# A change to a kernel

A Trainium2 kernel in raw Bass. Each change is traced through the code before it is run; then its result is given, and at the end why.

## The inputs

From the reference program:

~~~python
kernel_name = 'mk_recurrent_d2_jaxref_r8_7bb7ac'
~~~

The reference program's inputs, by name, type and shape:

~~~text
L0_attn_x: float32 [2, 1024, 128]
L0_attn_Wqkv: float32 [128, 384]
L0_attn_bqkv: float32 [384]
L0_attn_Wproj: float32 [128, 128]
L0_attn_bproj: float32 [128]
L0_ffn_norm_gamma: float32 [128]
L0_ffn_slot_norm_gamma: float32 [128]
L0_ffn_slot_embeds: float32 [8, 64, 128]
L0_ffn_w1: float32 [8, 128, 512]
L0_ffn_b1: float32 [8, 512]
L0_ffn_w2: float32 [8, 512, 128]
L0_ffn_b2: float32 [8, 128]
L1_attn_w_qkv: float32 [384, 128]
L1_attn_b_qkv: float32 [384]
L1_attn_w_out: float32 [128, 128]
L1_attn_b_out: float32 [128]
L1_ffn_wg: float32 [128, 16]
L1_ffn_bg: float32 [16]
L1_ffn_w1: float32 [16, 128, 32]
L1_ffn_b1: float32 [16, 32]
L1_ffn_w2: float32 [16, 32, 128]
L1_ffn_b2: float32 [16, 128]
L1_ffn_gamma: float32 [128]
L1_ffn_beta: float32 [128]
~~~

## The kernel

This version passes the check below. Parts that the changes do not touch are left out, as marked.

~~~python
from contextlib import ExitStack
import concourse.bass as bass
import numpy as np
# ... lines 4 to 9 stand in the diff
AX = mybir.AxisListType
P = 128
B, T, E = 2, 1024, 128
NT = B * T // P
TB = T // P
H, D = 16, 8
HG = 4
# ... lines 17 to 31 stand in the diff
LN_EPS = 1e-5
NE0, SL0, HID0 = 8, 64, 512
# ... lines 34 to 43 left out
UNITS, STEP = [], []
for half in range(2):
    first = 4 * half
# ... lines 47 to 50 left out
    STEP.append((len(UNITS), 4, half, [first], (0,)))
    UNITS += [[(first, h, q, 512, 0)] for h in range(HG)]
# ... lines 53 to 59 stand in the diff
HALF_END = [max(n for n in range(NS) if STEP[n][2] == half) for half in range(2)]
PATTERN = [[(i, 0, 512)] for i in (4, 5, 6, 7)] + [
# ... lines 62 to 64 left out
NM = 2 * len(PATTERN)
def place(step, head, j):
    first, count = STEP[step][0], STEP[step][1]
    for u in range(first, first + count):
        for piece in UNITS[u]:
            if piece[0] == j and piece[1] == head:
                return u, piece
# ... lines 72 to 78 stand in the diff
    "xT": (0.46, "A", (("ACT", 0.6),)), "v": (0.9, "A", (("ACT", 0.6),)), "qk": (0.88, "D", (("DVE", 2.25),)),
    "xrT": (0.46, "A", (("ACT", 0.6),)), "embT": (0.46, "A", (("ACT", 0.6),)),
# ... lines 81 to 87 left out
    "stat": (0, "", (("DVE", 2.8),)), "embstat": (0, "", (("DVE", 9.5),)),
    "emb": (0, "", (("POOL", 6.0),)),
# ... lines 90 to 100 stand in the diff
def cost(what):
    kind, arg = what[0], what[1:]
# ... lines 103 to 116 left out
def needs(what):
    kind, arg = what[0], what[1:]
    L, c = (arg + (0, 0))[:2]
# ... lines 120 to 124 left out
    if kind == "norm":
        return [("root", L, c)]
# ... lines 127 to 142 stand in the diff
        return [("norm", 0, L, 3)]
    if kind == "xrT":
# ... lines 145 to 204 left out
        return [("z", L, 3)]
    if kind == "lnroot":
# ... lines 207 to 235 stand in the diff
    if kind == "out":
        return [("pvout", n, u)] + ([("heads",) + divmod(n // GB - 1, 2)] if n >= GB else [])
# ... lines 238 to 249 left out
def streams():
    made = []
    for L in range(2):
# ... lines 253 to 259 stand in the diff
    made.append([("lt", u) for u in range(B * NB0)])
    made.append([("diag", u) for u in range(B * NB0)])
    made.append([w for u in range(B * NB0) for w in (("disp", u, 0), ("disp", u, 1), ("slot", u, 0), ("slot", u, 1))])
# ... lines 263 to 272 left out
        w for k in range(ROUNDS) for w in (("count", k), ("total", k))] + [("limit",), ("offs",)])
    made.append([("hid1", c, f) for c in range(4) for f in range(FC1)])
# ... lines 275 to 281 stand in the diff
    made.append([("mask", n, s) for n in groups for s in range(NS) if STEP[s][4]])
    made.append([("pv", n, s) for n in groups for s in range(NS)])
# ... lines 284 to 290 left out
def schedule():
    rows = streams()
    price, tail, users, follows = {}, {}, {}, {}
    for row in rows:
        for k, what in enumerate(row):
            price[what] = cost(what)
            follows[what] = row[k + 1] if k + 1 < len(row) else None
            for w in needs(what):
                users.setdefault(w, []).append(what)
# ... lines 300 to 305 stand in the diff
        if follows[what]:
            ends.append(max([pe] + [us for _, us in takers]) + tail[follows[what]])
        return max(ends, default=0.0)
    stack = list(price)
    while stack:
        what = stack[-1]
        left = [w for w in users.get(what, []) + [follows[what]] * bool(follows[what]) if w not in tail]
        if left:
            stack += left
# ... lines 315 to 321 stand in the diff
    waiting = [row[::-1] for row in rows]
    tiling, burst = None, None
    while any(waiting):
        ready = []
        for row in waiting:
            if not row or any(w not in done for w in needs(row[-1])):
                continue
            what = row[-1]
            kind = what[0]
# ... lines 331 to 342 stand in the diff
            placed = max(idle, key=lambda r: tail[r[1]])
# ... lines 344 to 350 stand in the diff
        kind = what[0]
        pe, ring, takers = price[what]
# ... lines 353 to 357 left out
        for engine, us in takers:
# ... lines 359 to 363 left out
        done[what] = end
        if kind in GELU:
# ... lines 366 to 368 left out
CELL, UNIT, NTH = {}, {}, {}
for what in ORDER:
    if cost(what)[1] == "A":
        CELL[what] = len(CELL)
    elif cost(what)[1] == "D":
        UNIT[what] = len(UNIT)
    NTH[what] = 1 + sum(w[0] == what[0] for w in NTH)
def summed(n, step):
    return n * NS + step + 1
def refine(eng, own, src, guess, work):
    for _ in range(3):
        own.link(eng.tensor_tensor(work, guess, guess, ALU.mult))
        own.link(eng.tensor_tensor(work, work, src, ALU.mult))
        own.link(eng.tensor_scalar(work, work, -0.5, 1.5, ALU.mult, ALU.add))
        own.link(eng.tensor_tensor(guess, guess, work, ALU.mult))
def normalise(eng, src, dst, mv, scale, tiles):
    for t in tiles:
        last = eng.tensor_scalar(dst[:, t, :], src[:, t, :], mv[:, t, 0:1], scale[:, t:t + 1], ALU.subtract, ALU.mult)
    return last
class Chain:
    def __init__(self, eng, sem):
        self.eng, self.sem, self.n = eng, sem, 0
    def link(self, ins):
        self.n += 1
        ins.then_inc(self.sem, 1)
        self.eng.wait_ge(self.sem, self.n)
def wait(eng, sem, value):
    if not isinstance(value, int) or value > 0:
        eng.wait_ge(sem, value)
def block_kernel(nc, a, out):
    ctx = ExitStack()
    with ctx:
        def sb(name, shape, dt=F32):
# ... lines 402 to 409 stand in the diff
        rot = sb("rot", [P, 2, T])
        gate = sb("gate", [P, NT, E])
        ident = sb("ident", [P, P])
        identb = sb("identb", [P, P], BF16)
        maskq = sb("maskq", [P, P], BF16)
        stat = sb("stat", [P, 7, 16])
        root = sb("root", [P, 2, 3, NT])
# ... lines 417 to 422 left out
        wv = sb("wv", [P, E])
        wp = sb("wp", [P, E])
# ... lines 425 to 438 stand in the diff
        attT = sb("attT", [P, 2, BANK])
        outT = sb("outT", [P, 2, BANK])
# ... lines 441 to 448 stand in the diff
        pick = sb("pick", [P, 4])
# ... lines 450 to 456 stand in the diff
        slotsT = F[:, 6144:7168].rearrange("p (b c) -> p b c", b=B)
        semb = F[:, 7168:7680].rearrange("p (k d) -> p k d", k=NB0)
        semT = F[:, 7680:8192]
# ... lines 460 to 473 left out
        before = F[:, 4480:4608]
# ... lines 475 to 486 left out
        ps = ctx.enter_context(nc.psum_tensor("ps", [P, 8, BANK], F32))
        def bank(n):
            return ps[:, n, :]
# ... lines 490 to 493 left out
        s_xin = [sem(f"x_in{c}") for c in range(4)]
        s_ident, s_masks, s_rot = sem("identity_in"), sem("masks_in"), sem("rotation_in")
        s_wA, s_wB, s_bv = sem("projection_weights"), sem("output_weights"), sem("value_bias")
        s_emb_in, s_f0 = sem("slots_in"), sem("soft_weights")
        s_we = [sem(f"expert_weights{s}") for s in range(4)]
        s_f1 = sem("routed_weights")
        s_pad, s_ones = sem("value_padding"), sem("key_ones")
        s_units_full = sem("units_full")
        s_units_read = [sem(f"units_read{s}") for s in range(2)]
# ... lines 503 to 514 stand in the diff
        s_logit, s_es, s_route, s_count = sem("logits"), sem("logit_exps"), sem("route"), sem("count")
        s_limit, s_taken, s_lnstat, s_ln = sem("limit"), sem("taken"), sem("z_moments"), sem("z_scaled")
        s_dve, s_pool = sem("vector_own"), sem("pool_own")
        s_out = sem("out_stored")
        block = ctx.enter_context(nc.Block())
        @block.sync
        def _(sp):
# ... lines 522 to 527 left out
            sp.dma_start(semb, a["slot_emb"]).then_inc(s_emb_in, 16)
            sp.dma_start(gam0[:, :, :], a["gam0"]).then_inc(s_f0, 16)
            sp.dma_start(b1c[:, :, :], a["b1_0"]).then_inc(s_f0, 16)
            sp.dma_start(b2b, a["b2_0"]).then_inc(s_f0, 16)
            for what in ORDER:
                kind, arg = what[0], what[1:]
                if kind == "store":
                    L, c = arg
                    b, half = divmod(c, 2)
# ... lines 537 to 575 stand in the diff
                        sp.wait_ge(s_cells_full, CELL["slot", B * NB0 - 1, 1] + 1)
                    else:
                        sp.wait_ge(s_units_full, UNIT["eo", (e - 4) // 2] + 1)
                    sp.dma_start(w1s[:, e % 4, :], a["w1_0"][:, e, :]).then_inc(s_we[e % 4], 16)
                    sp.dma_start(w2s[:, e % 4], a["w2_0"][:, e]).then_inc(s_we[e % 4], 16)
                elif kind == "ldwA":
                    last = UNIT["qk", 0, 3, 1]
                    sp.wait_ge(s_units_read[last % 2], last // 2 + 1)
# ... lines 584 to 590 left out
                elif kind == "ldf1":
                    sp.wait_ge(s_cells_read, CELL["mix", NT - 1] + 1)
                    for dst, name in ((wg, "wg"), (bgb, "bgb"), (rw1, "rw1"), (rw2, "rw2"), (rb1, "rb1"), (rb2, "rb2"),
                                      (gam1, "gam1"), (bet1, "bet1"), (blocksum, "blocksum"), (before, "before"),
                                      (rank, "rank"), (steps, "steps"), (spread, "spread")):
                        sp.dma_start(dst, a[name]).then_inc(s_f1, 16)
                elif kind == "res":
                    c, = arg
                    b, half = divmod(c, 2)
                    sp.wait_ge(s_added, NTH["add", 1, c])
                    sp.dma_start(out[b, half * BANK:half * BANK + BANK, :].rearrange("(i p) e -> p i e", p=P),
                                 x[:, 4 * c:4 * c + 4, :]).then_inc(s_out, 16)
            sp.wait_ge(s_out, 64)
        @block.gpsimd
# ... lines 605 to 638 stand in the diff
                    refine(pool, own, *(eroot[:, n, :] for n in range(3)))
                    for k in range(NB0):
                        last = pool.tensor_scalar(semb[:, k, :], semb[:, k, :], eroot[:, 1, k:k + 1], None, ALU.mult)
                    own.link(last)
                    pool.tensor_tensor(semb, semb, gam0[:, 1:2, :].to_broadcast([P, NB0, E]), ALU.mult).then_inc(s_emb, 1)
                elif kind == "xr":
# ... lines 645 to 647 left out
                    pool.wait_ge(s_norm, NTH["norm", 0, c, 3])
                    for t in range(4 * c, 4 * c + 4):
                        last = pool.tensor_scalar(xr[:, t, :], xn[:, t, :], root[:, 1, 1, t:t + 1], None, ALU.mult)
# ... lines 651 to 663 stand in the diff
                    slot = first % RING
                    pool.wait_ge(s_cells_read, CELL["exp", n, first + number - 1] + 1)
# ... lines 666 to 668 left out
                                                  channel_multiplier=-1)
                    last.then_inc(s_masked, 1)
# ... lines 671 to 680 stand in the diff
                    if L or b:
                        pool.wait_ge(s_cells_full, CELL[("attT",) + divmod(4 * L + 2 * b - 1, 4)] + 1)
                    pool.tensor_tensor(att[:, :, :, :], raw[:, :, :, :, 0:D].rearrange("p i g h c -> p (i g h) c"),
                                       rden[:, :, :, :].rearrange("p i g h -> p (i g h)").unsqueeze(2).to_broadcast(
                                           [P, TB * GB * HG, D]), ALU.mult).then_inc(s_heads, 1)
# ... lines 686 to 709 left out
        def _(act):
# ... lines 711 to 714 left out
            for what in ORDER:
                kind, arg = what[0], what[1:]
                at = 4 + CELL.get(what, 0) % 3
                pair = 2 * (UNIT.get(what, 0) % 2)
                if kind in ("xT", "xrT"):
                    c = arg[-1]
                    act.wait_ge(s_cells_full, CELL[what] + 1)
                    act.activation(xnT[:, BANK * c:BANK * c + BANK], bank(at), ACT.Copy).then_inc(s_cells_read, 1)
# ... lines 723 to 745 stand in the diff
                    act.activation(dispT[:, u % 2, :], two_banks(pair).rearrange("p n c -> p (n c)"), ACT.Exp,
                                   bias=stat[:, 2, u:u + 1], accum_out=stat[:, 3, u:u + 1]
                                   ).then_inc(s_units_read[pair // 2], 1)
                elif kind == "disp":
                    u, half = arg
                    act.wait_ge(s_cells_full, CELL[what] + 1)
                    act.activation(disp[:, u % 2, 4 * half:4 * half + 4, :].rearrange("p i c -> p (i c)"), bank(at), ACT.Copy
                                   ).then_inc(s_cells_read, 1)
                elif kind == "slot":
                    b, k = divmod(arg[0], NB0)
                    first = P * k + SL0 * arg[1]
# ... lines 757 to 800 left out
                elif kind == "hid1":
# ... lines 802 to 805 left out
                    act.activation(rhid[:, FC1 * (c % 2) + f, :], bank(at), ACT.Gelu, bias=rb1[:, f:f + 1]
                                   ).then_inc(s_cells_read, 1)
                elif kind == "exp":
                    n, u = arg
                    act.wait_ge(s_cells_full, CELL[what] + 1)
                    if n * NU + u >= RING:
                        act.wait_ge(s_pv, summed_steps(n * NU + u - RING))
                    act.activation(probs[:, u % RING, :], bank(at), ACT.Exp, scale=SCALE).then_inc(s_cells_read, 1)
                elif kind == "shift":
# ... lines 815 to 821 stand in the diff
                    n, half = arg
                    act.wait_ge(s_pv, summed(n, HALF_END[half]))
                    act.activation(outT[:, half, :], bank(7), ACT.Copy).then_inc(s_outT, 1)
                elif kind == "out":
                    n, half = arg
                    act.wait_ge(s_cells_full, CELL[what] + 1)
                    wait(act, s_heads, n // GB)
# ... lines 829 to 832 left out
        def _(dve):
# ... lines 834 to 844 left out
            def routes(part):
                logit, soft, low, pick1, pick2, tmp = sc
# ... lines 847 to 866 left out
                else:
# ... lines 868 to 873 left out
                    own.link(dve.tensor_scalar(both, both, float(B), None, ALU.mult))
# ... lines 875 to 880 stand in the diff
                unit = UNIT.get(what, 0)
                pair = 2 * (unit % 2)
                if kind == "stat":
                    L, c = arg
                    kinds, four = slice(0, 1 if L else 2), slice(4 * c, 4 * c + 4)
                    if L:
                        dve.wait_ge(s_added, NTH["add", 0, c])
# ... lines 888 to 896 left out
                elif kind == "root" and arg[0] == 0:
                    L, c = arg
                    four = slice(4 * c, 4 * c + 4)
                    dve.wait_ge(s_stat, NTH["stat", L, c])
                    refine(dve, own, *(root[:, :, n, four] for n in range(3)))
                elif kind == "norm" and arg[0] == 0:
                    L, c, k = arg
                    normalise(dve, x, xn, mv, root[:, 0, 1, :], range(4 * c + k, 4 * c + k + 1)).then_inc(s_norm, 1)
                elif kind == "qk":
                    L, c, n = arg
# ... lines 907 to 923 stand in the diff
                    own.link(dve.tensor_tensor(eroot[:, 0, :], emv[:, :, 0], emv[:, :, 0], ALU.mult))
                    own.link(dve.tensor_tensor(eroot[:, 0, :], eroot[:, 0, :], emv[:, :, 1], ALU.add))
                    own.link(dve.tensor_scalar(eroot[:, 0, :], eroot[:, 0, :], 1e-24 / E, None, ALU.max))
                    guess(eroot[:, 1, :], eroot[:, 0, :]).then_inc(s_embstat, 1)
                elif kind == "lt":
                    u, = arg
                    dve.wait_ge(s_units_full, unit + 1)
# ... lines 931 to 1035 left out
                elif kind == "max":
                    heads, pattern = 2 * (arg[1] % 2), arg[1] // 2
# ... lines 1038 to 1041 left out
                    dst = maxes[:, heads:heads + 2]
                    if pattern < 4:
                        src, dst = both, dst[:, :, 4 + pattern, 0]
                    elif pattern < 6:
                        i = 2 + 4 * (pattern - 4)
                        src, dst = both.rearrange("p h (n c) -> p h n c", n=2), dst[:, :, i:i + 2, 1]
                    else:
                        src = both.rearrange("p h (n c) -> p h n c", n=4)
                        dst = dst[:, :, 1:TB:2, 2] if pattern == 6 else dst[:, :, 4 * (pattern - 7):4 * (pattern - 7) + 4, 3]
# ... lines 1051 to 1060 left out
        def _(pe):
            def mm(out_, lhsT, rhs, first=True, last=True):
                return pe.matmul(out_, lhsT, rhs, start=first, stop=last)
            for what in ORDER:
                kind, arg = what[0], what[1:]
                cell, unit = CELL.get(what, 0), UNIT.get(what, 0)
                at, pair = 4 + cell % 3, 2 * (unit % 2)
# ... lines 1068 to 1130 left out
                elif kind == "eo":
                    k, = arg
                    pe.wait_ge(s_cells_read, CELL["hid", 2 * k + 1] + 1)
                    for b in range(B):
                        for c in range(HC0):
                            for e in (2 * k, 2 * k + 1):
                                low = SL0 * (e % 2)
# ... lines 1138 to 1200 left out
                elif kind == "hid1":
# ... lines 1202 to 1207 left out
                    last.then_inc(s_cells_full, 1)
                elif kind == "z":
                    c, k = arg
                    pe.wait_ge(s_cells_read, CELL["hid1", c, FC1 - 1] + 1)
                    b, i = divmod(4 * c + k, TB)
                    for f in range(FC1):
                        mm(quarter(pair, 0), rhid[:, FC1 * (c % 2) + f, P * k:P * k + P], rw2[:, f, :], f == 0, False)
                    q, half = divmod(i, 2)
# ... lines 1216 to 1223 stand in the diff
                            mm(bank(pair + k).rearrange("p (n c) -> p n c", n=4), identb[:, :],
# ... lines 1225 to 1254 stand in the diff
                    if diagonal:
                        pe.wait_ge(s_masked, NTH["mask", n, step])
# ... lines 1257 to 1263 stand in the diff
                    n, half = arg
                    pe.wait_ge(s_outT, 2 * n + half + 1)
                    for i in range(4):
                        last = pe.transpose(quarter(at, i), outT[:, half, P * i:P * i + P], ident[:, :])
                    last.then_inc(s_cells_full, 1)
# ... lines 1269 to 1281 left out
    row = np.arange(P)
    q, b, e = row // 32, row // 16 % 2, row % 16
    same = (b[:, None] == b) & (e[:, None] == e)
# ... lines 1285 to 1298 left out
    for L in range(2):
# ... lines 1300 to 1345 left out
~~~

## The check

Each version is built for the chip and then run in the instruction-level simulator with its race detector on. The run must end, and the outputs must be finite and agree with the reference within bounds. A version can fail by a data race, a semaphore race, a deadlock, NaN or inf, wrong values, a read of memory that it has not written, or a refusal by the build. The simulator fills memory that was never written with NaN and refuses most reads of bytes that still belong to an earlier tile. The race detector takes semaphore waits and drains, with what follows from them, as order. Queue order serves between TensorE's matmuls and transposes, except in the row-tile case below; on another engine it does not order a compute instruction's write after an earlier compute instruction's read, whatever the distance. It also counts as data races, when nothing orders them, two engines on one PSUM bank and 32-partition quadrant, reads included; two matmuls from different row tiles of one tiling mode into one bank and quadrant; and two Pool instructions in which different Q7 cores both read or both write the same 16 partitions, the cores being counted from each operand's start partition. A wait on an engine's compute instruction covers its earlier compute instructions. Most reads of SBUF or PSUM bytes last written under another tensor's name are refused, padding included.

## Change 1, to the kernel above

~~~diff
--- before.py
+++ after.py
@@ -4,6 +4,7 @@
 from concourse import mybir
 F32 = mybir.dt.float32
 BF16 = mybir.dt.bfloat16
+F32R = mybir.dt.float32r
 I32 = mybir.dt.int32
 ALU = mybir.AluOpType
 ACT = mybir.ActivationFunctionType
@@ -17,15 +18,16 @@
 GB = H // HG
 NG = B * GB
 SCALE = float(D) ** -0.5
-TERMS = 9
-KR = TERMS * D
-KM = KR + 2
-MR = 4 * D
+KR = 4 * D
+KM = KR + 3
+TILE = 64
+HALF_MASK = -(1 << 12)
 VC = D + 1
 VP = 32
-QUERY_COPIES = ((0, 0, 2), (2, 0, 3))
-KEY_COPIES = ((0, 0, 3), (3, 0, 2), (5, 1, 1), (6, 0, 1))
+QUERY_COPIES = (slice(0, 4, 2), slice(1, 4, 2))
+KEY_COPIES = (slice(0, 2), slice(2, 4))
 STORES = 16 * (len(QUERY_COPIES) + len(KEY_COPIES))
+LOADED = 3
 NEG = -1.0e30
 FLOOR = -3.0e38
 BANK = 512
@@ -53,7 +55,7 @@
     STEP.append((len(UNITS), 4, half, [first + 1, first + 3], (0, 384)))
     UNITS += [[(first + 1, h, q + 128, 384, 0), (first + 3, h, q + 384, 128, 384)] for h in range(HG)]
     STEP.append((len(UNITS), 2, half, [first + 2], (0, 256)))
-    UNITS += [[(first + 2, h, q + 256, 256, 0), (first + 2, h + 1, q + 256, 256, 256)] for h in (0, 2)]
+    UNITS += [[(first + 2, h, q + 256, 256, 0), (first + 2, h + 2, q + 256, 256, 256)] for h in range(2)]
 NU = len(UNITS)
 RING = NU // 3
 NS = len(STEP)
@@ -72,7 +74,7 @@
 def summed_steps(unit):
     n, u = divmod(unit, NU)
     return n * NS + next(k for k in range(NS) if u < STEP[k][0] + STEP[k][1]) + 1
-HOP, TILING, COLUMN, COLUMN4, LAND, SLACK = 0.2, 0.1, 0.000425, 0.0017, 4.0, 0.0
+HOP, TILING, COLUMN, COLUMN4, LAND, FIRST = 0.2, 0.1, 0.000425, 0.0017, 4.0, 3.0
 ENGINES = ("PE", "ACT", "DVE", "POOL", "SP")
 GELU = ("hid", "hid1")
 COST = {
@@ -90,11 +92,11 @@
     "diag": (0, "", (("DVE", 0.2), ("POOL", 2.0))), "rs": (0, "", (("DVE", 0.2),)), "heads": (0, "", (("DVE", 1.0), ("POOL", 2.0))),
     "routes": (0, "", (("DVE", 2.3),)), "count": (0, "", (("DVE", 1.7),)), "limit": (0, "", (("DVE", 2.2),)),
     "lnstat": (0, "", (("DVE", 2.8),)), "lnroot": (0, "", (("POOL", 2.4),)), "ln": (0, "", (("POOL", 1.6),)), "top": (0, "", (("DVE", 0.3), ("POOL", 0.5))),
-    "high": (0, "", (("ACT", 0.63),)), "middle": (0, "", (("ACT", 0.63),)), "silu": (0, "", (("ACT", 3.7),)),
+    "high": (0, "", (("DVE", 0.5),)), "silu": (0, "", (("ACT", 3.7),)),
     "es": (0, "", (("ACT", 0.4),)), "pvout": (0, "", (("ACT", 0.6),)),
-    "sum": (0, "", (("POOL", 1.27),)), "left": (0, "", (("POOL", 1.16),)), "low": (0, "", (("POOL", 1.16),)),
-    "xr": (0, "", (("POOL", 3.7),)), "vg": (0, "", (("POOL", 0.46),)), "add": (0, "", (("POOL", 2.6),)),
-    "store": (0, "", (("SP", 4.0),)), "ldmax": (0, "", (("SP", 1.3),)), "ldexp": (0, "", (("SP", 4.0),)),
+    "sum": (0, "", (("POOL", 1.27),)), "low": (0, "", (("POOL", 1.16),)),
+    "xr": (0, "", (("POOL", 3.7),)), "add": (0, "", (("POOL", 2.6),)),
+    "store": (0, "", (("SP", 2.4),)), "ld": (0, "", (("SP", 2.4),)),
     "ldw": (0, "", (("SP", 1.3),)), "ldwA": (0, "", (("SP", 2.0),)), "ldwB": (0, "", (("SP", 2.0),)),
     "ldf1": (0, "", (("SP", 8.0),)), "res": (0, "", (("SP", 0.7),)),
 }
@@ -127,16 +129,17 @@
     if kind == "xT":
         return [("norm", L, c, 3)]
     if kind == "v":
-        return [("xT", L, c)] + ([("vg", 4 * (c // 2) + 3), ("ldwA",)] if L else [])
+        return [("xT", L, c)] + ([("pv", GB * (c // 2) + GB - 1, NS - 1), ("ldwA",)] if L else [])
     if kind == "qk":
-        before = (L, c - 1) if c else (L - 1, 3)
-        return [("v", L, c)] + ([("low",) + before + (arg[2],)] if before[0] >= 0 else [])
+        before = c - 2 if c >= 2 else c + 2
+        made = [("store", L if c >= 2 else L - 1, before)] if L or c >= 2 else []
+        return [("v", L, c)] + made + ([("sum", L, c - 1, arg[2])] if c else [("sum", L - 1, 3, arg[2])] if L else [])
     if kind == "sum":
         return [("qk",) + arg]
     if kind == "high":
-        return [("sum",) + arg] + ([("store", L, c - 2)] if c >= 2 else [("store", 0, c + 2)] if L else [])
-    if kind in ("left", "middle", "low"):
-        return [({"left": "high", "middle": "left", "low": "middle"}[kind],) + arg]
+        return [("sum",) + arg]
+    if kind == "low":
+        return [("high",) + arg]
     if kind == "store":
         return [("low", L, c, 0), ("low", L, c, 1)]
     if kind == "xr":
@@ -207,29 +210,25 @@
         return [("lnstat", L)]
     if kind == "ln":
         return [("lnroot", L)]
-    if kind == "ldmax":
+    if kind == "ld":
         return [("store", n // NG, 2 * (n // GB % 2) + 1), ("store", n // NG, 2 * (n // GB % 2))] + (
-            [("max", n - 2, NM - 1)] if n >= 2 else [])
-    if kind == "ldexp":
-        return [("ldmax", n)] + ([("exp", n - 2, NU - 1)] if n >= 2 else [])
-    if kind == "vg":
-        return [("v", n // NG, 2 * (n // GB % 2) + k) for k in range(2)] + ([("pv", n - 2, NS - 1)] if n >= 2 else [])
+            [("max", n - LOADED, NM - 1), ("exp", n - LOADED, NU - 1)] if n >= LOADED else [])
     if kind == "max":
-        return [("ldmax", n)]
+        return [("ld", n)]
     if kind == "top":
-        return [("max", n, NM - 1)] + ([("shift", n - 1)] if n else [])
+        return [("max", n, NM - 1)] + ([("shift", n - 2)] if n >= 2 else [])
     if kind == "shift":
-        return [("top", n)] + ([("exp", n - 2, NU - 1)] if n >= 2 else []) + ([("exp", n - 1, 0)] if n else [])
+        return [("top", n)] + ([("exp", n - 1, 0)] if n else [])
     if kind == "exp":
         unit = n * NU + u - RING
-        return ([("shift", n), ("ldexp", n)] if u == 0 else []) + (
+        return ([("shift", n)] if u == 0 else []) + (
             [("pv",) + divmod(summed_steps(unit) - 1, NS)] if unit >= 0 else [])
     if kind == "mask":
         return [("exp", n, STEP[u][0] + STEP[u][1] - 1)]
     if kind == "pv":
         start = u in (0, HALF_END[0] + 1)
         return [("mask", n, u) if STEP[u][4] else ("exp", n, STEP[u][0] + STEP[u][1] - 1)] + (
-            [("vg", n)] if u == 0 else []) + (
+            [("v", n // NG, 2 * (n // GB % 2) + k) for k in range(2)] if u == 0 else []) + (
             [("pvout", n, 0) if u else ("pvout", n - 1, 1)] if start and (n or u) else [])
     if kind == "pvout":
         return [("pv", n, HALF_END[u])] + ([("out", n - 1, u)] if n else [])
@@ -253,7 +252,7 @@
         for c in range(4):
             made.append([("stat", L, c), ("root", L, c)] + [("norm", L, c, k) for k in range(4)] + [
                 ("xT", L, c), ("v", L, c), ("qk", L, c, 0), ("qk", L, c, 1)])
-            made += [[(kind, L, c, n) for kind in ("sum", "high", "left", "middle", "low")] for n in range(2)]
+            made += [[(kind, L, c, n) for kind in ("sum", "high", "low")] for n in range(2)]
         made.append([("store", L, c) for c in range(4)])
     made += [[("xr", c), ("xrT", c)] for c in range(4)]
     made.append([("embstat",), ("emb",), ("embT",)])
@@ -275,7 +274,7 @@
     made.append([("z", c, k) for c in range(4) for k in range(4)])
     made += [[("lnstat", c), ("lnroot", c)] + [("ln", c, k) for k in range(4)] for c in range(4)]
     groups = range(2 * NG)
-    made += [[("ldmax", n) for n in groups], [("ldexp", n) for n in groups], [("vg", n) for n in groups]]
+    made += [[("ld", n) for n in groups]]
     made.append([w for n in groups for w in [("max", n, u) for u in range(NM)] + [("top", n)]])
     made.append([("shift", n) for n in groups])
     made.append([("exp", n, u) for n in groups for u in range(NU)])
@@ -300,6 +299,8 @@
     def lasts(what):
         pe, ring, takers = price[what]
         return pe + sum(us + HOP for _, us in takers) + (LAND if takers and takers[0][0] == "SP" or what[0] == "shift" else 0.0)
+    def first(what):
+        return "PE" if price[what][0] else price[what][2][0][0]
     def behind(what):
         pe, ring, takers = price[what]
         ends = [lasts(what) + tail[w] for w in users.get(what, ())]
@@ -315,7 +316,7 @@
         else:
             tail[what] = behind(what)
             stack.pop()
-    order, done = [], {}
+    order, done, last = [], {}, {what: takers[-1][0] if takers else "PE" for what, (_, _, takers) in price.items()}
     clock = dict.fromkeys(ENGINES, 0.0)
     size = {"A": 3, "D": 2}
     rings = {"A": [0.0] * 3, "D": [0.0] * 2}
@@ -331,12 +332,14 @@
             if burst and kind != burst and (kind == "exp" or kind in GELU or kind in ("silu", "es", "lt", "lg")):
                 continue
             pe, ring, takers = price[what]
-            at = max([done[w] + HOP for w in needs(what)], default=0.0)
+            at = max([done[w] + (HOP if pe or takers[0][0] != last[w] else 0.0) for w in needs(what)], default=0.0)
+            if kind == "stat" and not what[1]:
+                at = FIRST + what[2]
             if ring:
                 at = max(at, rings[ring][-size[ring]] + HOP)
             ready.append((at, what, row))
         now = [r for r in ready if r[0] <= clock["PE"]]
-        idle = [r for r in now if not price[r[1]][0] and clock[price[r[1]][2][0][0]] <= clock["PE"] + SLACK]
+        idle = [r for r in now if not price[r[1]][0] and clock[price[r[1]][2][0][0]] <= clock["PE"]]
         turn = max(now, key=lambda r: tail[r[1]], default=None)
         fed = [r for r in now if price[r[1]][0]]
         if idle:
@@ -344,7 +347,7 @@
         elif turn:
             placed = turn if not fed or not price[turn[1]][0] else max(fed, key=lambda r: tail[r[1]])
         else:
-            placed = min(ready, key=lambda r: (r[0], -tail[r[1]]))
+            placed = min(ready, key=lambda r: (max(r[0], clock[first(r[1])]), -tail[r[1]]))
         at, what, row = placed
         row.pop()
         order.append(what)
@@ -402,8 +405,8 @@
             return ctx.enter_context(nc.sbuf_tensor(name, shape, dt))
         def sem(name):
             return ctx.enter_context(nc.semaphore(name))
-        q_dram = [nc.dram_tensor(f"q_thirds{n}", [B, 5, D, H, T], BF16, kind="Internal").ap() for n in range(2)]
-        k_dram = [nc.dram_tensor(f"k_thirds{n}", [B, 7, D, H, T], BF16, kind="Internal").ap() for n in range(2)]
+        q_dram = [nc.dram_tensor(f"q_halves{n}", [B, 4, D, H, T], F32, kind="Internal").ap() for n in range(2)]
+        k_dram = [nc.dram_tensor(f"k_halves{n}", [B, 4, D, H, T], F32, kind="Internal").ap() for n in range(2)]
         x = sb("x", [P, NT, E])
         xn = sb("xn", [P, NT, E])
         xnT = sb("xnT", [P, NT * P])
@@ -425,14 +428,11 @@
         bqk = sb("bqk", [P, 2])
         bv = sb("bv", [P, 2])
         bpb = sb("bpb", [P, E])
-        rope = sb("rope", [P, 2, 2, BANK])
-        third = sb("third", [P, 2, 2, 3, BANK], BF16)
-        qmx = sb("qmx", [P, 2, T], BF16)
-        kmx = sb("kmx", [P, 2, T], BF16)
-        qop = sb("qop", [P, 2, HG, T], BF16)
-        kop = sb("kop", [P, 2, HG, T], BF16)
+        rope = sb("rope", [P, 2, BANK])
+        halves = sb("halves", [P, 2, 2, 2, BANK])
+        qop = sb("qop", [P, LOADED, 2, T])
+        kop = sb("kop", [P, LOADED, 2, T])
         vals = sb("vals", [P, B, TB, H, VC])
-        vgrp = sb("vgrp", [P, 2, TB, HG, VP])
         probs = sb("probs", [P, RING, BANK])
         raw = sb("raw", [P, TB, GB, HG, VC])
         att = sb("att", [P, TB, GB * HG, D])
@@ -441,8 +441,8 @@
         rden = sb("rden", [P, TB, GB, HG])
         maxes = sb("maxes", [P, HG, TB, 4])
         top = sb("top", [P, 2, HG, TB])
-        shift = sb("shift", [P, 2, HG, TB], BF16)
-        shiftT = sb("shiftT", [2 * HG * TB, P], BF16)
+        shift = sb("shift", [P, 2, 2, 2, 2, TB], BF16)
+        shiftT = sb("shiftT", [2 * HG * TB, P])
         gam0 = sb("gam0", [P, 2, E])
         b1c = sb("b1c", [P, NE0, HC0])
         count = sb("count", [P, 3])
@@ -450,7 +450,7 @@
         chosen = sb("chosen", [P, 1], I32)
         tried = sb("tried", [P, 3], I32)
         need = sb("need", [P, 1])
-        F = sb("F", [P, 9984])
+        F = sb("F", [P, 9728])
         xr = F[:, 0:2048].rearrange("p (t e) -> p t e", t=NT)
         dispT = F[:, 2048:4096].rearrange("p (r t) -> p r t", r=2)
         disp = F[:, 4096:6144].rearrange("p (r i c) -> p r i c", r=2, i=TB)
@@ -503,12 +503,11 @@
         s_cells_full, s_cells_read = sem("cells_full"), sem("cells_read")
         s_stat, s_norm, s_xr = sem("row_moments"), sem("normed"), sem("soft_xr")
         s_embstat, s_emb = sem("slot_moments"), sem("soft_emb")
-        s_summed, s_high, s_left, s_middle, s_low = (sem(w) for w in ("summed", "high", "less_high", "middle", "low"))
+        s_summed, s_high, s_low = sem("summed"), sem("high"), sem("low")
         s_stored = [sem(f"stored{r}") for r in range(2)]
-        s_mload = [sem(f"max_operands{r}") for r in range(2)]
-        s_xload = [sem(f"exp_operands{r}") for r in range(2)]
-        s_shift_in = [sem(f"shift_in{r}") for r in range(2)]
-        s_vgrp, s_rowtop, s_top, s_masked, s_pv = sem("group_values"), sem("row_tops"), sem("shift_ready"), sem("diagonal_masked"), sem("values_summed")
+        s_load = [sem(f"operands{r}") for r in range(LOADED)]
+        s_shift_in = [sem(f"shift_in{r}") for r in range(LOADED)]
+        s_clear, s_rowtop, s_top, s_masked, s_pv = sem("sums_cleared"), sem("row_tops"), sem("shift_ready"), sem("diagonal_masked"), sem("values_summed")
         s_outT, s_rden, s_heads, s_added = sem("sums_copied"), sem("denominators"), sem("heads_normalised"), sem("x_added")
         s_colmax, s_colsum, s_diag, s_rowmax, s_rsum = sem("column_max"), sem("column_sum"), sem("column_scaled"), sem("row_max"), sem("row_scale")
         s_silu = sem("gate_ready")
@@ -537,39 +536,30 @@
                     span = slice(half * BANK, half * BANK + BANK)
                     for n, dram, copies in ((0, q_dram[L], QUERY_COPIES), (1, k_dram[L], KEY_COPIES)):
                         sp.wait_ge(s_low, NTH["low", L, c, n])
-                        for a0, first, number in copies:
-                            sp.dma_start(dram[b, a0:a0 + number, :, :, span].rearrange("a d h t -> (d h) a t"),
-                                         third[:, half, n, first:first + number, :]).then_inc(s_stored[half], 16)
-                elif kind == "ldmax":
+                        for places in copies:
+                            sp.dma_start(dram[b, places, :, :, span].rearrange("a d h t -> (d h) a t"),
+                                         halves[:, half, n, :, :]).then_inc(s_stored[half], 16)
+                elif kind == "ld":
                     n, = arg
-                    L, b, heads = n // NG, n // GB % 2, slice(n % GB * HG, n % GB * HG + HG)
+                    r, L, b = n % LOADED, n // NG, n // GB % 2
                     for half in range(2):
                         sp.wait_ge(s_stored[half], STORES * (2 * L + b + 1))
-                    if n >= 2:
-                        sp.wait_ge(s_units_full, UNIT["max", n - 2, NM - 1] + 1)
-                    for dst, dram, a0 in ((qmx, q_dram[L], 0), (kmx, k_dram[L], 3)):
-                        sp.dma_start(dst[:, n % 2, :], dram[b, a0:a0 + 4, :, heads, :].rearrange("a d h t -> h (a d) t")
-                                     ).then_inc(s_mload[n % 2], 16)
-                elif kind == "ldexp":
-                    n, = arg
-                    r, L, b, heads = n % 2, n // NG, n // GB % 2, slice(n % GB * HG, n % GB * HG + HG)
-                    if n >= 2:
-                        sp.wait_ge(s_cells_full, CELL["exp", n - 2, NU - 1] + 1)
+                    if n >= LOADED:
+                        sp.wait_ge(s_units_full, UNIT["max", n - LOADED, NM - 1] + 1)
+                        sp.wait_ge(s_cells_full, CELL["exp", n - LOADED, NU - 1] + 1)
                     else:
-                        sp.wait_ge(s_ones, 2)
-                    q_rows = q_dram[L][b, 2:5, :, heads, :].rearrange("a d h t -> (a d) (h t)")
-                    k_rows = k_dram[L][b, 0:5, :, heads, :].rearrange("a d h t -> (a d) (h t)")
-                    for i in range(3):
-                        rows_i = slice(3 * D * i, 3 * D * i + 3 * D)
-                        sp.dma_start(qop[rows_i, r, :, :].rearrange("p h t -> p (h t)"), q_rows).then_inc(s_xload[r], 16)
-                        sp.dma_start(kop[rows_i, r, :, :].rearrange("p h t -> p (h t)"),
-                                     k_rows[D * i:D * i + 3 * D, :]).then_inc(s_xload[r], 16)
+                        sp.wait_ge(s_ones, 4 * LOADED)
+                    for dst, dram in ((qop, q_dram[L]), (kop, k_dram[L])):
+                        for t in range(2):
+                            heads = slice(n % GB * HG + t, n % GB * HG + HG, 2)
+                            sp.dma_start(dst[TILE * t:TILE * t + KR, r, :, :],
+                                         dram[b, :, :, heads, :].rearrange("a d h t -> (a d) h t")).then_inc(s_load[r], 16)
                 elif kind == "shift":
                     n, = arg
                     sp.wait_ge(s_cells_read, CELL[what] + 1)
-                    for part in range(2):
-                        sp.dma_start(qop[KR + part:KR + part + 1, n % 2, :, :],
-                                     shiftT[HG * TB * part:HG * TB * part + HG * TB, :]).then_inc(s_shift_in[n % 2], 16)
+                    for t in range(2):
+                        sp.dma_start(qop[TILE * t + KR + 1:TILE * t + KM, n % LOADED, :, :],
+                                     shiftT[HG * TB * t:HG * TB * t + HG * TB, :]).then_inc(s_shift_in[n % LOADED], 16)
                 elif kind == "ldw":
                     e, = arg
                     if e < 4:
@@ -605,34 +595,27 @@
         def _(pool):
             own = Chain(pool, s_pool)
             pool.memset(vals[:, :, :, :, :], 1.0).then_inc(s_pad, 1)
-            for r in range(2):
-                pool.memset(vgrp[:, r], 0.0).then_inc(s_pad, 1)
-            pool.wait_ge(s_pad, 3)
+            pool.wait_ge(s_pad, 1)
             for what in ORDER:
                 kind, arg = what[0], what[1:]
                 if kind == "sum":
                     L, c, n = arg
                     unit = UNIT["qk", L, c, n]
                     pool.wait_ge(s_units_read[unit % 2], unit // 2 + 1)
-                    pool.tensor_tensor(rope[:, 0, n, :], rope[:, 0, n, :], rope[:, 1, n, :], ALU.add).then_inc(s_summed, 1)
-                elif kind == "left":
-                    L, c, n = arg
-                    pool.wait_ge(s_summed, NTH["sum", L, c, n])
-                    pool.wait_ge(s_high, NTH["high", L, c, n])
-                    pool.tensor_tensor(rope[:, 0, n, :], rope[:, 0, n, :], third[:, c % 2, n, 0, :],
-                                       ALU.subtract).then_inc(s_left, 1)
+                    whole = halves[:, c % 2, n, 1, :]
+                    pool.tensor_tensor(whole, whole, rope[:, n, :], ALU.add).then_inc(s_summed, 1)
                 elif kind == "low":
                     L, c, n = arg
-                    pool.wait_ge(s_left, NTH["left", L, c, n])
-                    pool.wait_ge(s_middle, NTH["middle", L, c, n])
-                    pool.tensor_tensor(third[:, c % 2, n, 2, :], rope[:, 0, n, :], third[:, c % 2, n, 1, :],
-                                       ALU.subtract).then_inc(s_low, 1)
+                    pool.wait_ge(s_high, NTH["high", L, c, n])
+                    whole = halves[:, c % 2, n, 1, :]
+                    pool.tensor_tensor(whole, whole, halves[:, c % 2, n, 0, :], ALU.subtract).then_inc(s_low, 1)
                 elif kind == "root" and arg[0]:
                     L, c = arg
                     pool.wait_ge(s_stat, NTH["stat", L, c])
                     refine(pool, own, *(root[:, 0, n, 4 * c:4 * c + 4] for n in range(3)))
                 elif kind == "norm" and arg[0]:
                     L, c, k = arg
+                    pool.wait_ge(s_added, NTH["add", 0, c])
                     normalise(pool, x, xn, mv, root[:, 0, 1, :], range(4 * c + k, 4 * c + k + 1)).then_inc(s_norm, 1)
                 elif kind == "emb":
                     pool.wait_ge(s_embstat, 1)
@@ -651,13 +634,6 @@
                     own.link(last)
                     pool.tensor_tensor(xr[:, four, :], xr[:, four, :], gam0[:, 0:1, :].to_broadcast([P, 4, E]),
                                        ALU.mult).then_inc(s_xr, 1)
-                elif kind == "vg":
-                    n, = arg
-                    b, heads = n // GB % 2, slice(n % GB * HG, n % GB * HG + HG)
-                    pool.wait_ge(s_cells_read, CELL["v", n // NG, 2 * b + 1] + 1)
-                    if n >= 2:
-                        pool.wait_ge(s_pv, summed(n - 2, NS - 1))
-                    pool.tensor_copy(vgrp[:, n % 2, :, :, 0:VC], vals[:, b, :, heads, :]).then_inc(s_vgrp, 1)
                 elif kind == "mask":
                     n, step = arg
                     first, number = STEP[step][0], STEP[step][1]
@@ -671,10 +647,13 @@
                 elif kind == "top":
                     n, = arg
                     pool.wait_ge(s_rowtop, n + 1)
-                    if n:
-                        pool.wait_ge(s_cells_full, CELL["shift", n - 1] + 1)
-                    own.link(pool.tensor_copy(shift[:, 0], top[:, n % 2]))
-                    pool.tensor_tensor(shift[:, 1], top[:, n % 2], shift[:, 0], ALU.subtract).then_inc(s_top, 1)
+                    if n >= 2:
+                        pool.wait_ge(s_cells_full, CELL["shift", n - 2] + 1)
+                    for t in range(2):
+                        high, heads = shift[:, n % 2, t, 0], top[:, n % 2, t:HG:2, :]
+                        own.link(pool.tensor_copy(high, heads))
+                        last = pool.tensor_tensor(shift[:, n % 2, t, 1], heads, high, ALU.subtract)
+                    last.then_inc(s_top, 1)
                 elif kind == "heads":
                     L, b = arg
                     pool.wait_ge(s_rden, NTH["heads", L, b])
@@ -723,23 +702,14 @@
                 elif kind == "v":
                     L, c = arg
                     act.wait_ge(s_cells_full, CELL[what] + 1)
-                    act.wait_ge(s_pad, 3)
+                    act.wait_ge(s_pad, 1)
                     if L:
-                        act.wait_ge(s_vgrp, GB * (c // 2) + GB)
+                        act.wait_ge(s_pv, summed(GB * (c // 2) + GB - 1, NS - 1))
                     act.activation(vals[:, c // 2, 4 * (c % 2):4 * (c % 2) + 4, :, 0:D].rearrange("p k h c -> p (k h) c"),
                                    bank(at).rearrange("p (n c) -> p n c", c=D), ACT.Copy).then_inc(s_cells_read, 1)
                 elif kind == "embT":
                     act.wait_ge(s_cells_full, CELL[what] + 1)
                     act.activation(semT, bank(at), ACT.Copy).then_inc(s_cells_read, 1)
-                elif kind == "high":
-                    L, c, n = arg
-                    act.wait_ge(s_summed, NTH["sum", L, c, n])
-                    wait(act, s_stored[c % 2], STORES * (2 * L + c // 2))
-                    act.activation(third[:, c % 2, n, 0, :], rope[:, 0, n, :], ACT.Copy).then_inc(s_high, 1)
-                elif kind == "middle":
-                    L, c, n = arg
-                    act.wait_ge(s_left, NTH["left", L, c, n])
-                    act.activation(third[:, c % 2, n, 1, :], rope[:, 0, n, :], ACT.Copy).then_inc(s_middle, 1)
                 elif kind == "lt":
                     u, = arg
                     act.wait_ge(s_colmax, NTH[what])
@@ -815,7 +785,7 @@
                     n, = arg
                     act.wait_ge(s_cells_full, CELL[what] + 1)
                     if n:
-                        act.wait_ge(s_shift_in[(n - 1) % 2], 32 * ((n - 1) // 2 + 1))
+                        act.wait_ge(s_shift_in[(n - 1) % LOADED], 32 * ((n - 1) // LOADED + 1))
                     act.activation(shiftT[:, :], bank(at)[0:2 * HG * TB, 0:P // 2].bitcast(BF16), ACT.Copy
                                    ).then_inc(s_cells_read, 1)
                 elif kind == "pvout":
@@ -875,6 +845,7 @@
                     for b in range(B):
                         last = dve.tensor_tensor(route[:, :, b, :], masked[:, b], both, ALU.mult)
                     last.then_inc(s_route, 1)
+            dve.memset(bank(7), 0.0).then_inc(s_clear, 1)
             own.link(dve.memset(maxes[:, :, :, :], FLOOR))
             for what in ORDER:
                 kind, arg = what[0], what[1:]
@@ -907,17 +878,25 @@
                     dve.wait_ge(s_units_full, unit + 1)
                     dve.wait_ge(s_rot, 16)
                     if L or c:
-                        dve.wait_ge(s_low, NTH[("low", L, c - 1, n) if c else ("low", 0, 3, n)])
+                        dve.wait_ge(s_summed, NTH[("sum", L, c - 1, n) if c else ("sum", 0, 3, n)])
+                    wait(dve, s_stored[c % 2], STORES * (2 * L + c // 2))
                     half = P // 2
                     span = slice(BANK * (c % 2), BANK * (c % 2) + BANK)
-                    dve.scalar_tensor_tensor(rope[:, 0, n, :], bank(pair), bqk[:, n:n + 1], rot[:, 0, span], ALU.add, ALU.mult)
+                    dve.scalar_tensor_tensor(halves[:, c % 2, n, 1, :], bank(pair), bqk[:, n:n + 1], rot[:, 0, span], ALU.add, ALU.mult)
                     for src, dst in ((slice(half, P), slice(0, half)), (slice(0, half), slice(half, P))):
-                        last = dve.scalar_tensor_tensor(rope[dst, 1, n, :], ps[src, pair, :], bqk[src, n:n + 1],
+                        last = dve.scalar_tensor_tensor(rope[dst, n, :], ps[src, pair, :], bqk[src, n:n + 1],
                                                         rot[src, 1, span], ALU.add, ALU.mult)
                     last.then_inc(s_units_read[pair // 2], 1)
+                elif kind == "high":
+                    L, c, n = arg
+                    dve.wait_ge(s_summed, NTH["sum", L, c, n])
+                    dve.tensor_scalar(halves[:, c % 2, n, 0, :].bitcast(I32), halves[:, c % 2, n, 1, :].bitcast(I32), HALF_MASK, None,
+                                      ALU.bitwise_and).then_inc(s_high, 1)
                 elif kind == "embstat":
-                    for r in range(2):
-                        dve.memset(kop[64:KM, r], 1.0).then_inc(s_ones, 1)
+                    for r in range(LOADED):
+                        for t in range(2):
+                            dve.memset(qop[TILE * t + KR:TILE * t + KM, r, :, :], 0.0).then_inc(s_ones, 1)
+                            dve.memset(kop[TILE * t + KR:TILE * t + KM, r, :, :], 1.0).then_inc(s_ones, 1)
                     dve.wait_ge(s_emb_in, 16)
                     dve.wait_ge(s_f0, 48)
                     moments(semb, ebn, emv, range(NB0))
@@ -1216,8 +1195,8 @@
                     mm(quarter(pair, 0), taken[:, P * half:P * half + P], rb2[:, q, b, :], False, True).then_inc(s_units_full, 1)
                 elif kind == "max":
                     n, u = arg
-                    r, heads, pieces, diagonal = n % 2, (2 * (u % 2), 2 * (u % 2) + 1), PATTERN[u // 2], u // 2 >= 7
-                    pe.wait_ge(s_mload[r], 32 * (n // 2 + 1))
+                    r, pieces, diagonal = n % LOADED, PATTERN[u // 2], u // 2 >= 7
+                    pe.wait_ge(s_load[r], 64 * (n // LOADED + 1))
                     pe.wait_ge(s_masks, 32)
                     if diagonal:
                         for k in range(2):
@@ -1225,30 +1204,34 @@
                                maskq[:, :].unsqueeze(1).to_broadcast([P, 4, P]), True, False)
                     c = 0
                     for i, k0, w in pieces:
-                        for k, h in enumerate(heads):
-                            rows_h = slice(MR * h, MR * h + MR)
-                            last = mm(bank(pair + k)[:, c:c + w], qmx[rows_h, r, P * i:P * i + P],
-                                      kmx[rows_h, r, k0:k0 + w], not diagonal, not diagonal or c + w == BANK)
+                        for t in range(2):
+                            rows_t = slice(TILE * t, TILE * t + KR + 1)
+                            last = mm(bank(pair + t)[:, c:c + w], qop[rows_t, r, u % 2, P * i:P * i + P].bitcast(F32R),
+                                      kop[rows_t, r, u % 2, k0:k0 + w].bitcast(F32R), not diagonal,
+                                      not diagonal or c + w == BANK)
                         c += w
                     last.then_inc(s_units_full, 1)
                 elif kind == "exp":
                     n, u = arg
-                    r = n % 2
+                    r = n % LOADED
                     if u == 0:
-                        pe.wait_ge(s_xload[r], 96 * (n // 2 + 1))
-                        pe.wait_ge(s_shift_in[r], 32 * (n // 2 + 1))
+                        pe.wait_ge(s_load[r], 64 * (n // LOADED + 1))
+                        pe.wait_ge(s_shift_in[r], 32 * (n // LOADED + 1))
                     for j, h, q, w, c in UNITS[u]:
-                        last = mm(bank(at)[:, c:c + w], kop[0:KM, r, h, P * j:P * j + P], qop[0:KM, r, h, q:q + w])
+                        rows_h = slice(TILE * (h % 2), TILE * (h % 2) + KM)
+                        last = mm(bank(at)[:, c:c + w], kop[rows_h, r, h // 2, P * j:P * j + P].bitcast(F32R),
+                                  qop[rows_h, r, h // 2, q:q + w].bitcast(F32R))
                     last.then_inc(s_cells_full, 1)
                 elif kind == "shift":
                     pe.wait_ge(s_top, arg[0] + 1)
                     pe.transpose(bank(at)[0:2 * HG * TB, 0:P // 2].bitcast(BF16),
-                                 shift[:, :, :, :].rearrange("p a h i -> p (a h i)"), identb[:, :]).then_inc(s_cells_full, 1)
+                                 shift[:, arg[0] % 2].rearrange("p t a h i -> p (t a h i)"), identb[:, :]).then_inc(s_cells_full, 1)
                 elif kind == "pv":
                     n, step = arg
                     first, number, half, keys, diagonal = STEP[step]
                     if step == 0:
-                        pe.wait_ge(s_vgrp, n + 1)
+                        pe.wait_ge(s_clear, 1)
+                        pe.wait_ge(s_cells_read, CELL["v", n // NG, 2 * (n // GB % 2) + 1] + 1)
                     if step in (0, HALF_END[0] + 1):
                         wait(pe, s_outT, 2 * n + half)
                     pe.wait_ge(s_cells_read, CELL["exp", n, first + number - 1] + 1)
@@ -1257,7 +1240,7 @@
                     for j in keys:
                         for h in range(HG):
                             u, (_, _, q, w, c) = place(step, h, j)
-                            last = mm(ps[VP * h:VP * h + VP, 7, q % BANK:q % BANK + w], vgrp[:, n % 2, j, h, :],
+                            last = mm(ps[VP * h:VP * h + VC, 7, q % BANK:q % BANK + w], vals[:, n // GB % 2, j, n % GB * HG + h, :],
                                       probs[:, u % RING, c:c + w], j == 0, step == HALF_END[half] and j == keys[-1])
                     last.then_inc(s_pv, 1)
                 elif kind == "out":
~~~

### Trace

1. Hunks in order.
   - Constants: `F32R`, `KR=32`, `KM=35`, `TILE=64`, `HALF_MASK=-4096`, `STORES=64`, `LOADED=3`.
   - Units pair `h` with `h + 2`.
   - Scheduler: costs, needs, streams, `first`, `last`, `FIRST`.
   - Buffers: DRAM halves in F32; `rope`, `halves`, `qop`, `kop`, `shift`, `shiftT`; `qmx`, `kmx`, `third`, `vgrp` go; `F` shrinks to 9728.
   - Semaphores: `s_load[3]`, `s_shift_in[3]`, `s_clear`.
   - SP: stores, one `ld`, `shift`.
   - Pool: `sum`, `low`, `norm`, `top`; `vg` goes.
   - ACT: `high` and `middle` go; the waits of `v` and `shift` change.
   - DVE: bank 7 memset, `qk`, `high`, `embstat`.
   - PE: `max`, `exp`, `shift`, `pv`.

2. Space per partition: `rope` -4096 bytes, `third` to `halves` +4096, `qmx`/`kmx` -8192, `qop`/`kop` 2 x (24576 - 16384) = +16384, `vgrp` -8192, `shift` +128, `shiftT` +256, `F` -1024. The sum is -640, so SBUF use falls. Whether an unprinted view of `F` reaches past 9728 cannot be seen; the printed ones end at 8192.

3. Do the four terms make a full product? The query copies `slice(0,4,2)` and `slice(1,4,2)` put high, low at places 0, 2 and again at 1, 3: hi, hi, lo, lo. The key copies give hi, lo, hi, lo. All four products appear once. The AND with 0xFFFFF000 keeps 12 significant bits, and the remainder has at most 12, so the split is sound. The AND on int32 views is raw-bit, which the Trainium skill describes as exact on VectorE.

4. `halves` reuse. `qk` for L=0, c=2 writes `halves[:, 0, n, 1]` after `s_stored[0]` reaches 64 * (0 + 1); store c=0 makes 2 + 2 DMAs of 16 = 64. For L=1, c=3 the wait is 64 * 3, after stores (0,1), (0,3), (1,1). Could a later store's increments meet that wait? The next store of the half follows `s_low`, which follows this very `qk`, so no. Pool's `low` and DVE's `high` of the old contents precede that store through `s_low`.

5. `rope` has a single slot per n. DVE waits `s_summed` for the previous chunk's `sum`, its only reader. Pool's `sum` waits `s_units_read` on the last of three DVE writes, which covers the write into `halves`. Then `sum` -> `s_summed` -> `high` -> `s_high` -> `low` is a chain of waits, so Pool's in-place subtract is ordered. Does DVE block itself? `qk` needs the store and the previous `sum` in `needs`, so their producers precede it in ORDER.

6. Load shapes. `heads = slice(n % GB * HG + t, ..., 2)` gives heads t and t+2. The destination is [32, 2, 1024] and the source (a d)=32, h=2, t=1024. Four DMAs make 64, matching `64 * (n // LOADED + 1)`. For n=3, slot 0: SP waits for the last max and last exp of group 0 on PE, both of which waited on the first 64. That closes the slot and the semaphore.

7. Constant rows. `embstat` makes 3 x 2 x 2 = 12 increments and `ld` waits `4 * LOADED` = 12. Rows 32..34 and 96..98 start on quadrants. `qop` row 32 is zero and `kop` row 32 is one, so the 33-row `max` adds 0. Rows 33 and 34 receive the shift later, and `max` does not read them.
   Can SP block for ever on `s_ones`? `needs("ld")` does not name `embstat`. But `embstat` has no printed predecessor, while layer-0 `stat` now starts at `FIRST + c`, and `ld` lies behind stat, norm, qk and store. So `embstat` likely comes ahead of it. Its own waits are for DMAs issued before SP's loop.

8. Shift. `top` for tile t reads heads t, t+2 into `shift[:, n%2, t, part]`. The transpose has 64 columns in order t, part, head, i. The DMA takes rows 32t..32t+31, 32 x 128 = 4096 elements, into two partitions of 2 x 1024: 4096, in part, head, token order. `shiftT` is F32, so there is no cast. `shift[n%2]` waits for transpose n-2; `shiftT` waits for 32 from DMA n-1. Rows 33, 34 of slot n%3 are free because `ld` n, earlier on SP, waited for exp n-3. The `top` buffer's writer stands in lines left out; its pool reader still takes `n % 2`.

9. PE row tiles. `max` sends tile 0 to `bank(pair)` and tile 1 to `bank(pair+1)`, with `u % 2` selecting heads 2(u%2)+t, as the DVE side's `heads` expects. The mask matmul spans all 128 rows, a different mode from the 64-row tiles, so the two-row-tile rule does not catch it, and it stands on the same queue. In `exp`, would two pieces in one bank use both tiles? The step with keys first+2 pairs h with h+2, and the first+1/first+3 step uses one h; one tile per bank in every unit. Units with other tiles reach the same bank three cells later; the PE wait for the ring's read stands in lines left out and is untouched.

10. `pv` now writes 9 of 32 partitions per quadrant, while `pvout` reads all of bank 7. Are partitions 9..31 written? `dve.memset(bank(7), 0.0)` writes them; PE waits `s_clear` at step 0 and ACT follows through `s_pv`. Matmul start clears bits, not data, so the zeros stay finite. Cells use banks 4..6 and pairs 0..3, hence no other printed user of bank 7.

11. `vals` instead of `vgrp`. PE waits on the read count of the second `v` chunk; the later wait on the exp cell covers every earlier cell, the first chunk included, since it lies behind `ld`. Layer 1's `v` waits `s_pv` for the last group of the same batch, (n+1)*NS, so the overwrite is ordered. Column 8 is still the 1.0 of the pool memset; `s_pad` is now 1 and every printed waiter uses 1.

12. Pool `norm` gains a wait on `s_added`; the `add` lies behind it through stat and root, so no cycle. F32R operands have even widths and start at partitions 0 and 64; a builder rule on their producers is something the Trainium skill does not say.

13. Weighing: no printed line leaves a race, an unwritten read or a cycle. The riskiest new access is the full read of bank 7 after the 9-row outputs, closed by the `s_clear` memset; next come the two row tiles in `exp`, closed by pairing `h + 2`. What remains is F32R legality and hidden views of `F`. The forecast is a pass.

Verdict before the run: it passes the check (chance of passing: 75 in 100).

### Result

The version passed the check.

## Why change 1 passed

A near version failed with a data race:

~~~text
PsumBankConflict: PSUM bank conflict (core 0): PE WRITE(ps) and the earlier PE WRITE(ps) both use PSUM bank 6, partitions 0-31, and nothing orders them: the earlier instruction is PE instruction #296 and engine PE is only synchronized with PE instructions through #279. PSUM collision: two Tensor Engine matmuls from different row tiles (stationary operands at SBUF partitions 0 and 64, tiling mode 64x128) write the same PSUM bank quadrant (partitions 0-127 and 0-127) without ordering. The PE array runs different row tiles of one tiling mode concurrently; on trn2 this is NRT error 1004 (PSUM_COLLISION) at 4 or more fp32 columns per matmul and silently wrong sums at 1-2 columns.
[cut]
~~~

From that version to this one:

~~~diff
--- before.py
+++ after.py
@@ -56,5 +56,5 @@
     UNITS += [[(first + 1, h, q + 128, 384, 0), (first + 3, h, q + 384, 128, 384)] for h in range(HG)]
     STEP.append((len(UNITS), 2, half, [first + 2], (0, 256)))
-    UNITS += [[(first + 2, h, q + 256, 256, 0), (first + 2, h + 1, q + 256, 256, 256)] for h in (0, 2)]
+    UNITS += [[(first + 2, h, q + 256, 256, 0), (first + 2, h + 2, q + 256, 256, 256)] for h in range(2)]
 NU = len(UNITS)
 RING = NU // 3
@@ -610,6 +610,11 @@
                     whole = halves[:, c % 2, n, 1, :]
                     pool.tensor_tensor(whole, whole, halves[:, c % 2, n, 0, :], ALU.subtract).then_inc(s_low, 1)
+                elif kind == "root" and arg[0]:
+                    L, c = arg
+                    pool.wait_ge(s_stat, NTH["stat", L, c])
+                    refine(pool, own, *(root[:, 0, n, 4 * c:4 * c + 4] for n in range(3)))
                 elif kind == "norm" and arg[0]:
                     L, c, k = arg
+                    pool.wait_ge(s_added, NTH["add", 0, c])
                     normalise(pool, x, xn, mv, root[:, 0, 1, :], range(4 * c + k, 4 * c + k + 1)).then_inc(s_norm, 1)
                 elif kind == "emb":
~~~

The fragile spot is the two-piece exp unit. `rows_h = slice(TILE * (h % 2), TILE * (h % 2) + KM)` puts even heads on the row tile at partition 0 and odd heads at 64, while both pieces write one cell, `bank(at)`. The rule comes from the message and the Trainium skill's PSUM page: matmuls from different row tiles of one tiling mode may not write one bank and quadrant unordered, and queue order does not count there.

The near version paired `h + 1` for `h in (0, 2)`, so heads 0 and 1, then 2 and 3, met in one bank. Its message gives bank 6, stationary partitions 0 and 64, mode 64x128. It does not name the unit. `max` writes only banks 0 to 3, and bank 6 is a cell (`4 + cell % 3`), so a unit of the `first + 2` step is likely.

`(first + 2, h + 2, ...)` with `range(2)` pairs 0 with 2 and 1 with 3: one row tile per bank. The other units use one head each, and `max` gives each tile its own bank, `bank(pair + t)`. In the kernel before the change the same `h + 1` pairing was harmless, since every head's operand was `kop[0:KM, r, h, ...]`, starting at partition 0.

On a chip. No chip run of this version is shown, and a pass in the simulator leaves that open.

The trace in hindsight. Step 9 decided it: it asked whether the two pieces in one bank use both tiles and closed that with the `h + 2` pairing, the very line the near version lacks. Recounted against the code: the space sum of -640 bytes, 64 per store and per load, 12 ones increments, 4096 shift elements.

Step 7 rested on a guess about where the scheduler places `embstat`, whose needs are not printed. Step 9's ring waits, the writer of `top` in step 8 and the hidden views of `F` in step 2 stand in left-out lines. The pass settles for build and simulator that F32R operands are accepted, that no view overruns 9728 columns, and that SP does not block on `s_ones`.

To carry over. When a change moves operands from one row tile to several, list for every PSUM bank the start partitions and tiling modes of all matmuls that write it, and check that pieces of one tiling mode packed into one bank and quadrant share a row tile or are ordered by a wait or an explicit drain.
